# A change to a kernel

A Trainium2 kernel in raw Bass. Each change is traced through the code before it is run; then its result is given, and at the end why.

## The kernel

This version passes the check below. Parts that the changes do not touch are left out, as marked.

~~~python
from contextlib import ExitStack
import concourse.bass as bass
from concourse import mybir
import numpy as np
P = 128
N, E = 6250, 100000
F, S, V = 160, 64, 32
NB = -(-N // P)
NBE = NB + NB % 2
NN = NB * P
EC = -(-E // P)
EN = EC * P
SW = 2 * P
W = (EN + NB * (SW - 1)) // SW
W = -(-W // 20) * 20
Q = -(-W // P)
R0, R1 = 8, 32
RZ = R1 + V
CH = 17
PIECES = EC // CH
assert PIECES * CH == EC and PIECES % 2 == 0
EARLY = 10
A0 = F + 6 * V + F
RH = 3 * V + F
XU = 3 * V + A0
TM = S + 3 * V + 3 * V
TW = TM + 3 * V
PSLOTS, TSLOTS = 10, 5
PAIRS = W // 2
PTURNS = PAIRS // PSLOTS
# ... lines 31 to 35 left out
assert PTURNS * PSLOTS == PAIRS and PSLOTS % TSLOTS == 0 and PSLOTS % 2 == 0
GZ = 2 * F + 2 * S
KC = A0 // P
HG = -(-NB // 4)
assert KC * P == A0
WB = 0
WT = KC * F
WU = WT + TM + 3 * V
WF = WU + F
WG = WF + 2 * F
W110 = WG + GZ
WC = W110 + 8 * S
WS = WC + V
C_ID, C_TRI, C_ONE, C_IOTA, C_WIN = 0, P, 2 * P, 3 * P, 4 * P
# ... lines 50 to 52 left out
def program(nc, xin, rec0, rec1, key0, key1, wsmall, wscale, wbig, const, out):
    f32, i32 = mybir.dt.float32, mybir.dt.int32
    ALU, ACT, AX = mybir.AluOpType, mybir.ActivationFunctionType, mybir.AxisListType
    ds = bass.ds
    ctx = ExitStack()
    with ctx:
        ctx.enter_context(nc.allow_non_contiguous_dma(reason="short tables"))
        def sb(name, shape, dt=f32):
            return ctx.enter_context(nc.sbuf_tensor(name, shape, dt))
        def sem(name):
# ... lines 63 to 69 stand in the diff
        baseD = [nc.dram_tensor(f"bases{l}", [1, Q * P], f32).ap() for l in range(2)]
        acc = sb("acc", [P, NB * A0])
        acc1 = acc[:, 0:NB * F]
        hS = sb("hS", [P, NB, F])
        RW = (TSLOTS * XU + 2 * P) * 4
        room = sb("room", [P, RW])
        ws = sb("ws", [P, WS])
# ... lines 77 to 80 left out
        srec = sb("srec", [P, 2, CH * R1], i32)
        spos = sb("spos", [P, 2, CH], i32)
        keyp = sb("keyp", [P, TSLOTS, 4])
        tab = sb("tab", [P, LEAD + W], i32)
        ps = ctx.enter_context(nc.psum_tensor("ps", [P, 8, 512], f32))
        ident, tri, ones, iota = (cst[:, c:c + P] for c in (C_ID, C_TRI, C_ONE, C_IOTA))
# ... lines 87 to 95 left out
        dummy = [early(DUM * r).bitcast(i32) for r in (R0, R1)]
# ... lines 97 to 107 left out
        pos_ready, pos_stored = sem("pos_ready"), sem("pos_stored")
# ... lines 109 to 118 left out
        piece = [[sem(f"piece{l}{h}") for h in range(2)] for l in range(2)]
        sent = [[sem(f"sent{l}{h}") for h in range(2)] for l in range(2)]
# ... lines 121 to 128 left out
        added = [sem(f"added{l}") for l in range(2)]
        added_first = [sem(f"added_first{l}") for l in range(2)]
        attr_in, attr_t, attr_c, gate_mm, gate_done = sem("attr_in"), sem("attr_t"), sem("attr_c"), sem("gate_mm"), sem("gate_done")
        rwz_clear = sem("rwz_clear")
        e_mul, z_sum, v_add, s_add, msg = sem("e_mul"), sem("z_sum"), sem("v_add"), sem("s_add"), sem("msg")
        wbig_in, u_x_in = sem("wbig_in"), sem("u_x_in")
        agg_c, agg_t, agg_t_sb, agg_mm, agg_sb = sem("agg_c"), sem("agg_t"), sem("agg_t_sb"), sem("agg_mm"), sem("agg_sb")
        h_t, h_t_sb, z1_mm, z1_used = sem("h_t"), sem("h_t_sb"), sem("z1_mm"), sem("z1_used")
        u_norm, u_fin, g_made = sem("u_norm"), sem("u_fin"), sem("g_made")
        w000_scaled = sem("w000_scaled")
        z0_prod, z0_t, z0_t_sb, z0_mm = sem("z0_prod"), sem("z0_t"), sem("z0_t_sb"), sem("z0_mm")
# ... lines 140 to 150 stand in the diff
        at[0] = 0
        def part(words):
            at[0] += words
            assert at[0] <= RW
            return room[:, at[0] - words:at[0]]
        at[0] = 0
# ... lines 157 to 168 left out
        u0s = part(P)
        x1b = [part(3 * V) for _ in range(2)]
        cT = [acc[:, A0:A0 + 512], part(512)]
        o1, o1s = acc[:, 0:12 * V], acc[:, 12 * V:15 * V]
        st6, mv, jk = (acc[:, 15 * V + o:15 * V + o + k] for o, k in ((0, 6), (8, 4), (12, 1)))
        rwf = rwz.rearrange("p s c r -> p (s c r)")
# ... lines 175 to 182 stand in the diff
            assert at[0] <= NB * A0
            return acc[:, at[0] - words:at[0]]
        tb = late(TSLOTS * 4 * TW).rearrange("p (s c f) -> p s c f", s=TSLOTS, c=4)
        oh1 = late(TSLOTS * 4 * P).rearrange("p (s c f) -> p s c f", s=TSLOTS, c=4)
        sc = late(2 * 4 * F).rearrange("p (s c f) -> p s c f", s=2, c=4)
        mg = late(2 * 4 * F).rearrange("p (s c f) -> p s c f", s=2, c=4)
        gt = late(2 * 4 * F).rearrange("p (s c f) -> p s c f", s=2, c=4)
        mq = late(2 * 4 * 6 * V).rearrange("p (s c f) -> p s c f", s=2, c=4)
        azt = late(2 * 2 * P).rearrange("p (s f) -> p s f", s=2)
# ... lines 192 to 209 stand in the diff
            with loop(eng, 1, PTURNS - 1) as it:
                for s in range(PSLOTS):
                    one(it, s)
            for s in range(PSLOTS):
                one(PTURNS - 1, s)
        def at_least(eng, sem, value):
            if not isinstance(value, int) or value > 0:
                eng.wait_ge(sem, value)
        def pairs(eng, node):
            node(0, 0, first=True)
            node(1, 1)
            with loop(eng, 1, (NB - 1) // 2) as i:
# ... lines 222 to 226 left out
        def store_positions(sp, l, part):
            lo, hi = ((0, EARLY * CH), (EARLY * CH, EC))[part]
            sp.wait_ge(pos_ready, 2 * l + part + 1)
            sp.dma_start(posD[l][:, lo:hi], posi[:, lo:hi].bitcast(i32)).then_inc(pos_stored, 16)
        def fill(eng, l):
            eng.wait_ge(dummy_ready, l + 1)
            r = (R0, R1)[l]
            eng.dma_start(eD[l].rearrange("(p n m) r -> p n (m r)", p=P, m=DUM),
                          dummy[l].rearrange("p (o f) -> p o f", o=1).to_broadcast((P, FILLS, DUM * r))).then_inc(filled[l], 16)
        def send(sp, part):
            def one(j, h, first):
                k = j * 2 + h
                if not first:
                    sp.wait_ge(sent[0][h], j * (16 * CH))
                sp.dma_start(spos[:, h, :], posD[0][:, ds(k * CH, CH)]).then_inc(piece[0][h], 16)
                sp.dma_start(srec[:, h, 0:CH * R0], rec0[:, ds(k * (CH * R0), CH * R0)]).then_inc(piece[0][h], 16)
            sp.wait_ge(pos_stored, 16 * (part + 1))
# ... lines 244 to 246 left out
            with loop(sp, *((1, EARLY // 2), (EARLY // 2, PIECES // 2))[part]) as j:
                for h in range(2):
                    one(j, h, False)
        def load_tables(sp, l):
            sp.wait_ge(tabs_stored, 32 * (l + 1))
            if l == 1:
                sp.wait_ge(added[0], PAIRS)
# ... lines 254 to 256 left out
            for h in range(2):
                sp.wait_ge(sent[l][h], 16 * CH * (PIECES // 2))
        def records(sp, l, rw, used):
            def one(it, h):
                at_least(sp, used, it * PSLOTS + (h - 1) * HALF)
                sp.dma_start(rw[:, h * HALF:(h + 1) * HALF, :, :].rearrange("p s (w c) r -> p (s w) (c r)", w=2),
                             eD[l][ds((it * 2 + h) * (HALF * 2 * SW), HALF * 2 * SW), :].rearrange("(q p c) r -> p q (c r)", p=P, c=2)
# ... lines 264 to 266 left out
            with loop(sp, 1, PTURNS) as it:
                for h in range(2):
                    one(it, h)
        def nodes_io(sp):
            def rows(b):
                sp.wait_ge(t_sb, b + 1)
                sp.dma_start(tD[ds(b * P, P), :], tS).then_inc(u_t_out, 16)
            def one(b, first):
                if not first:
                    sp.wait_ge(y_done, b)
# ... lines 277 to 284 stand in the diff
            rows(NB - 1)
        @block.sync
        def _(sp):
            sp.dma_start(keys.bitcast(i32), key0).then_inc(in_key[0], 16)
            sp.dma_start(cst[:, :], const).then_inc(in_c, 16)
            fill(sp, 0)
            sp.dma_start(xs, xin.rearrange("(b p) f -> p b f", p=P)).then_inc(in_x, 16)
            sp.dma_start(ws[:, :], wsmall).then_inc(in_ws, 16)
# ... lines 293 to 304 left out
            store_tables(1)
            load_tables(sp, 0)
            records(sp, 0, rw0, summed[0])
            sp.wait_ge(summed[0], PAIRS)
            sp.dma_start(room[:, 0:S * S // 2 + V * V], wbig).then_inc(wbig_in, 16)
            nodes_io(sp)
# ... lines 311 to 329 stand in the diff
                    pool.wait_ge(piece[l][h], (j + 1) * 32)
                    pool.sem_inc(pool_go, 1)
                    for k in range(CH):
                        nc.gpsimd.indirect_dma_start(
# ... lines 334 to 350 stand in the diff
                        one(j - 1, 1)
                        fetch(j, 1, False)
                        one(j, 0)
                    one(PIECES // 2 - 1, 1)
                    for h in range(2):
                        pool.wait_ge(sent[l][h], 16 * CH * (PIECES // 2))
                else:
                    with loop(pool, 0, PIECES // 2) as j:
                        for h in range(2):
                            one(j, h)
            def rows_of(table, dst, idx, done):
                nc.gpsimd.indirect_dma_start(out=dst, out_offset=None, in_=table,
                                             in_offset=bass.IndirectOffsetOnAxis(ap=idx, axis=0)).then_inc(done, 16)
            def gather0(it, s):
# ... lines 365 to 367 left out
                at_least(pool, summed[0], q - TSLOTS + 1)
# ... lines 369 to 371 left out
            def gather1(it, s):
                q = it * PSLOTS + s
                if s % HALF == 0:
                    pool.wait_ge(rec_in[1][s // HALF], (it + 1) * 16)
                at_least(pool, v_add, q - TSLOTS + 1)
                pool.sem_inc(pool_go, 1)
                for c in range(4):
# ... lines 379 to 390 stand in the diff
            v = nc.vector
            class Steps:
                def __init__(self, s, start=0):
                    self.s, self.n, self.start = s, 0, start
                def inc(self, ins):
                    self.n += 1
# ... lines 397 to 401 left out
            for l, r in ((0, R0), (1, R1)):
                c.link(v.memset(dummy[l], 0))
                v.memset(dummy[l].rearrange("p (m r) -> p m r", r=r)[:, :, 1:2], 2 * NN).then_inc(dummy_ready, 1)
            def ranks(l):
                dve.wait_ge(in_key[l], 16)
                if l:
                    dve.wait_ge(pos_stored, 32)
# ... lines 409 to 412 left out
                for b in range(NBE):
                    dve.wait_ge(dv_cnt[l], b + 1)
                    v.tensor_scalar(eq[0], blkf, iota[:, ds(b, 1)], 0.0, ALU.is_equal, ALU.add,
                                    accum_out=cnt[:, ds(b, 1)]).then_inc(dv_cnt[l], 1)
# ... lines 417 to 422 left out
                c.link(v.tensor_scalar(nwin, tot, float(SW - 1), None, ALU.add))
# ... lines 424 to 426 left out
                c.link(v.tensor_tensor_scan(wend, ones[:, 0:NBE], nwin, 0.0, ALU.mult, ALU.add))
                c.link(v.tensor_tensor(exc, wend, nwin, ALU.subtract))
                c.link(v.tensor_scalar(exc, exc, float(SW), -1.0, ALU.mult, ALU.add))
                c.link(v.tensor_tensor(off, exc, ps[:, 0, 0:NBE], ALU.add))
                steps = 1
                for part, (lo, hi) in enumerate(((0, EARLY * CH), (EARLY * CH, EC))):
# ... lines 433 to 435 left out
                    for j in range(NBE // 2):
                        for h in range(2):
# ... lines 438 to 440 left out
                            v.tensor_tensor_scan(run[h][:, 0:m], ones[:, 0:1].to_broadcast((P, m)), eq[h][:, 0:m],
                                                 off[:, ds(b, 1)], ALU.mult, ALU.add).then_inc(dv_rank[l], 1)
                            dve.wait_ge(dv_rank[l], k + 1)
                            v.tensor_scalar(eq[1 - h][:, 0:m], blkf[:, lo:hi], iota[:, ds(b + 1, 1)], None,
                                            ALU.is_equal).then_inc(dv_rank[l], 1)
                            v.copy_predicated(rank[:, lo:hi], eq[h][:, 0:m].bitcast(i32), run[h][:, 0:m]).then_inc(dv_rank[l], 1)
                            if part == 0:
                                v.tensor_copy(off[:, ds(b, 1)], run[h][:, m - 1:m]).then_inc(dv_rank[l], 1)
# ... lines 449 to 452 left out
                for q in range(Q):
                    i = cst[:, C_WIN + q:C_WIN + q + 1]
                    c.link(v.tensor_scalar(mask[:, 0:NB], wend[:, 0:NB], i, None, ALU.is_le))
                    c.link(v.tensor_reduce(wb_[:, q:q + 1], mask[:, 0:NB], AX.X, ALU.add))
# ... lines 457 to 463 left out
            c.link(v.tensor_tensor(ws[:, :], ws[:, :], scl, ALU.mult))
            dve.wait_ge(in_x, 16)
            for b in range(NB):
                v.bn_stats(stats[:, ds(b, 1), :].rearrange("p b s -> p (b s)"),
                           xs[:, ds(b, 1), :].rearrange("p b s -> p (b s)")).then_inc(dv_bn, 1)
            dve.wait_ge(dv_bn, NB)
            me, mo, ve, vo = (stats[:, :, k:k + 1].rearrange("p b s -> p (b s)") for k in (1, 4, 2, 5))
            c.link(v.tensor_tensor(mean, me, mo, ALU.add))
# ... lines 472 to 474 left out
            c.link(v.tensor_tensor(var, ve, vo, ALU.add))
            c.link(v.tensor_scalar(var, var, 1.0 / F, EPS, ALU.mult, ALU.add))
            v.tensor_tensor(var, var, tmpn, ALU.add).then_inc(var_ready, 1)
# ... lines 478 to 481 left out
            c.link(v.tensor_tensor(hS[:, :, :], xs, over(mean), ALU.subtract))
            c.link(v.tensor_tensor(hS[:, :, :], hS[:, :, :], over(rstd), ALU.mult))
            v.tensor_scalar(hS[:, :, :], hS[:, :, :], 0.0, None, ALU.max).then_inc(h_ready, 1)
            ranks(1)
            dve.wait_ge(pos_stored, 64)
# ... lines 487 to 494 left out
            def one_hot(dst, key, n):
                return v.tensor_tensor(dst, iota.rearrange("p (o f) -> p o f", o=1).to_broadcast((P, n, P)),
                                       key.rearrange("p (c o) -> p c o", o=1).to_broadcast((P, n, P)), ALU.is_equal)
            def blocks_of(pair, n):
                _, numbers = nc.values_load_multi_w_load_instructions(
                    tab[0:1, ds(pair * 2 + LEAD, 2 * n)], engines=(mybir.EngineType.DVE,), min_val=0, max_val=NB - 1,
                    skip_runtime_bounds_check_because="the table's numbers are clamped to NB - 1 where they are made")
                return numbers
            def add0(q, s, w, block):
                if w == 0:
                    dve.wait_ge(summed[0], q + 1)
                    at_least(dve, added[0], q)
                else:
                    dve.wait_ge(added_first[0], q + 1)
                a = acc[:, ds(block * A0, A0)]
                v.tensor_tensor(a, a, ps[:, 2 * (s % 2) + w, :], ALU.add).then_inc((added_first, added)[w][0], 1)
            numbers0 = [None] * HALF
            def edges0(it, s):
                q, t5 = it * PSLOTS + s, s % TSLOTS
                behind = not (isinstance(it, int) and it == 0 and s == 0)
# ... lines 515 to 521 left out
                if behind:
# ... lines 523 to 525 left out
                if behind:
                    add0(q - 1, s - 1, 1, numbers0[t5][1])
            pair_turns(dve, edges0)
            last_two = blocks_of(PAIRS - 1, 1)
            for w in range(2):
                add0(PAIRS - 1, PSLOTS - 1, w, last_two[w])
            dve.wait_ge(added[0], PAIRS)
            dve.wait_ge(wbig_in, 16)
            v.tensor_scalar(w000, w000, 5120.0 ** -0.5, None, ALU.mult).then_inc(w000_scaled, 1)
            U_DVE, U_FIN = 5, 7
            def finish(b, k, first=False):
                po = ps[:, 7, 0:F]
                if k == 0:
                    dve.wait_ge(u_x_in, (b + 1) * 16)
                    v.tensor_tensor(xb, xb, hS[:, ds(b, 1), :].rearrange("p b f -> p (b f)"), ALU.add).then_inc(u_fin, 1)
# ... lines 541 to 547 stand in the diff
                                           o1s.rearrange("p (k w) -> p k w", k=3), 1.0 / 64,
                                           po[:, S:F].rearrange("p (k w) -> p k w", k=3), ALU.mult, ALU.add).then_inc(u_fin, 1)
                    dve.wait_ge(u_fin, b * U_FIN + 1)
                    v.tensor_tensor(y[:, 0:S], po[:, 0:S], xb[:, 0:S], ALU.add).then_inc(u_fin, 1)
                elif k == 2:
                    dve.wait_ge(u_fin, b * U_FIN + 3)
                    v.tensor_tensor(y[:, S:F], y[:, S:F], xb[:, S:F], ALU.add).then_inc(y_done, 1)
                elif k == 3:
                    dve.wait_ge(y_done, b + 1)
# ... lines 557 to 562 left out
                elif k == 5:
                    dve.wait_ge(u_fin, b * U_FIN + 7)
                    v.tensor_scalar(mv[:, 2:3], mv[:, 1:2], EPS, None, ALU.add).then_inc(u_var, 1)
            def normalised(b, k):
# ... lines 567 to 569 left out
                elif k == 1:
                    dve.wait_ge(u_norm, b * 2 + 1)
                    v.tensor_scalar(hb, y, mv[:, 0:1], mv[:, 3:4], ALU.subtract, ALU.mult).then_inc(u_norm, 1)
                else:
                    dve.wait_ge(u_norm, b * 2 + 2)
                    v.tensor_scalar(hb, hb, 0.0, None, ALU.max).then_inc(h2_done, 1)
            def node(b, p, first=False):
# ... lines 577 to 581 left out
                def z0_product(j):
# ... lines 583 to 586 left out
                    v.tensor_tensor(pz[:, 512 * (j % 3):512 * (j % 3) + 512].rearrange("p (u v) -> p u v", v=S),
                                    hS[:, ds(b, 1), 8 * j:8 * j + 8].rearrange("p b (u o) -> p (b u) o", o=1).to_broadcast((P, 8, S)),
# ... lines 589 to 599 left out
                def g_sum(half):
                    dve.wait_ge(g_made, b * 2 + half + 1)
                    v.tensor_tensor(pz[:, 0:512], pz[:, 0:512], pz[:, 512:1024], ALU.add).then_inc(g_done, 1)
# ... lines 603 to 611 left out
                def out1_sum(u):
                    dve.wait_ge(z1_used, b * 4 + u + 1)
                    n.inc(v.tensor_reduce(o1[:, u * 3 * V:(u + 1) * 3 * V], mb.rearrange("p (c j) -> p c j", j=16), AX.X, ALU.add))
                def behind(part, k):
                    if not first:
                        part(b - 1, k)
                dve.wait_ge(agg_sb, b + 1)
                g_product(0)
                behind(finish, 0)
                g_sum(0)
                out1(0)
                if not first:
                    finish(b - 1, 1, isinstance(b, int) and b == 1)
                out1_sum(0)
                behind(finish, 2)
                g_product(1)
                behind(finish, 3)
                g_sum(1)
                out1(1)
                behind(finish, 4)
                out1_sum(1)
                behind(finish, 5)
                z0_product(0)
                z0_product(1)
                behind(normalised, 0)
                out1(2)
                behind(normalised, 1)
                z0_product(2)
                behind(normalised, 2)
# ... lines 641 to 648 left out
                if not first:
                    dve.wait_ge(y_done, b)
                after(4)
                n.inc(v.tensor_reduce(o1s, o1.rearrange("p (u c) -> p c u", u=4), AX.X, ALU.add))
                assert n.n == U_DVE, n.n
            pairs(dve, node)
            for k in range(6):
                finish(NB - 1, k)
# ... lines 657 to 663 stand in the diff
                if w == 0:
                    dve.wait_ge(summed[1], q + 1)
                    at_least(dve, added[1], q)
                else:
                    dve.wait_ge(added_first[1], q + 1)
                a = acc1[:, ds(block * F, F)]
                v.tensor_tensor(a, a, ps[:, 4 + s % 2, w * F:w * F + F], ALU.add).then_inc((added_first, added)[w][1], 1)
            def vectors(q, s):
                t2 = s % 2
                dve.wait_ge(scaled[1], q + 1)
                v.tensor_tensor(mg[:, t2, :, S:F], mq[:, t2, :, 0:3 * V], sc[:, t2, :, S:F], ALU.add).then_inc(v_add, 1)
            def scalars(q, s):
                t2 = s % 2
                dve.wait_ge(gate_done, q + 1)
                v.tensor_tensor(mg[:, t2, :, 0:S].rearrange("p (w c) u -> p w c u", w=2),
                                ps[:, 2 * t2:2 * t2 + 2, 2 * F:GZ].rearrange("p w (c u) -> p w c u", c=2),
                                sc[:, t2, :, 0:S].rearrange("p (w c) u -> p w c u", w=2), ALU.add).then_inc(s_add, 1)
# ... lines 681 to 684 left out
            def edges1(it, s):
                q, t2, t5 = it * PSLOTS + s, s % 2, s % TSLOTS
                start = isinstance(it, int) and it == 0
# ... lines 688 to 692 left out
                at_least(dve, v_add, q - 1)
# ... lines 694 to 698 left out
                at_least(dve, attr_t, q - 1)
                v.tensor_reduce(rwz[:, t2, :, R1:RZ], mq[:, t2, :, 3 * V:6 * V].rearrange("p c (v d) -> p c v d", d=3),
                                AX.X, ALU.add).then_inc(z_sum, 1)
# ... lines 702 to 711 left out
            last_six = blocks_of(PAIRS - 3, 3)
            for k in (3, 2, 1):
                for w in range(2):
                    add1(PAIRS - k, PSLOTS - k, w, last_six[2 * (3 - k) + w])
                if k == 3:
                    vectors(PAIRS - 1, PSLOTS - 1)
# ... lines 718 to 737 stand in the diff
            fill(act, 1)
            act.wait_ge(var_ready, 1)
            a.activation(tmpn, var, ACT.Sqrt).then_inc(std_ready, 1)
            act.wait_ge(pos_ready, 1)
            act.dma_start(keys.bitcast(i32), key1).then_inc(in_key[1], 16)
            act.wait_ge(h_ready, 1)
            rows = hD.rearrange("(b p) f -> p b f", p=P)
            act.dma_start(rows[:, :, 3 * V:6 * V], hS[:, :, S:F]).then_inc(h_stored, 16)
            act.dma_start(rows[:, :, 6 * V:RH], hS[:, :, 0:S]).then_inc(h_stored, 16)
            for g in range(HG):
                n = min(4, NB - 4 * g)
                act.wait_ge(x0_t, g + 1)
                at_least(act, c_mm, g - 1)
                a.activation(x0T[g % 2][0:S, 0:n * P], ps[0:S, 1 + g % 2, 0:n * P], ACT.Copy).then_inc(x0_t_sb, 1)
                act.wait_ge(c_mm, g + 1)
                a.activation(hC[:, 4 * g:4 * g + n, :].rearrange("p b (w k) -> p b w k", k=3),
                             ps[:, 3 + g % 2, 0:n * V].rearrange("p (b w o) -> p b w o", b=n, o=1).to_broadcast((P, n, V, 3)),
                             ACT.Copy).then_inc(c_sb, 1)
            act.wait_ge(c_sb, HG)
            act.dma_start(rows[:, :, 0:3 * V], hC).then_inc(h_stored, 16)
            def dist(it, s):
# ... lines 759 to 761 left out
                at_least(act, built[0], q - TSLOTS + 1)
                for w in range(2):
                    last = a.activation(keyp[:, t5, 2 * w:2 * w + 2], rw0[:, s, 2 * w:2 * w + 2, 1:2].rearrange("p c o -> p (c o)"),
                                        ACT.Identity, bias=base[:, ds(q * 2 + w, 1)])
                last.then_inc(key_done[0], 1)
                act.wait_ge(row_in[0][t5], (it * (PSLOTS // TSLOTS) + s // TSLOTS + 1) * 64)
                for c in range(4):
                    last = a.activation(xu[:, t5, c, RH + 6 * V:XU], xu[:, t5, c, 3 * V:RH], ACT.Copy,
                                        scale=rw0[:, s, c, 5:6].bitcast(f32))
                last.then_inc(scaled[0], 1)
            act.wait_ge(tab_in, 48)
            pair_turns(act, dist)
            def copy_sums(b, first=False):
                h = hS[:, ds(b, 1), :].rearrange("p b f -> p (b f)")
# ... lines 776 to 778 left out
                a.activation(ab, acc[:, ds(b * A0, A0)], ACT.Copy).then_inc(agg_c, 1)
                a.activation(cat[:, S:2 * S], h[:, 0:S], ACT.Copy)
                act.wait_ge(agg_t, b + 1)
                a.activation(aT, ps[:, 5, :], ACT.Copy).then_inc(agg_t_sb, 1)
            def copy_aggregates(b, p, first=False):
                act.wait_ge(agg_mm, b + 1)
                a.activation(cat[:, 0:S], ps[:, 5, 0:S], ACT.Copy)
# ... lines 786 to 788 left out
                h = hS[:, ds(b, 1), :].rearrange("p b f -> p (b f)")
                a.activation(x1b[p].rearrange("p (k u) -> p u k", k=3), h[:, S:F].rearrange("p (u k) -> p u k", k=3), ACT.Copy)
                a.activation(aS[p], ps[:, 5, 0:F], ACT.Copy).then_inc(agg_sb, 1)
            def copy_factors(b, p):
                act.wait_ge(h_t, b + 1)
                a.activation(catT[p], ps[:, 6, 0:P], ACT.Copy)
                a.activation(x1T[p][0:3 * V, :], ps[0:3 * V, 6, P:2 * P], ACT.Copy).then_inc(h_t_sb, 1)
            def std(b):
                act.wait_ge(u_var, b + 1)
                a.activation(mv[:, 2:3], mv[:, 2:3], ACT.Sqrt).then_inc(u_std, 1)
            def copy_h2(b):
# ... lines 800 to 811 stand in the diff
                def g_copy(half):
                    act.wait_ge(g_t, b * 2 + half + 1)
                    if not first:
                        act.wait_ge(z0_mm, b * 8)
                    a.activation(gT[:, half * 512:half * 512 + 512], ps[:, 4, :], ACT.Copy).then_inc(g_t_sb, 1)
                def z0_copy(j):
# ... lines 818 to 820 left out
                    a.activation(cT[j % 2], ps[:, 2 + j % 2, :], ACT.Copy).then_inc(z0_t_sb, 1)
                if not last:
                    copy_sums(b + 1)
                g_copy(0)
                if not last:
                    copy_aggregates(b + 1, 1 - p, first)
                g_copy(1)
                if not last:
# ... lines 829 to 833 left out
                for j in range(8):
# ... lines 835 to 837 left out
                    if j == 5 and not first:
                        copy_rows(b - 1, isinstance(b, int) and b == 1)
                copy_halves(b, first)
            def copy_halves(b, first=False):
# ... lines 842 to 844 left out
                a.activation(u0s, ps[:, 4, 0:P], ACT.Copy).then_inc(u0_c, 1)
            act.wait_ge(added[0], PAIRS)
# ... lines 847 to 853 left out
            def attributes(it, s):
# ... lines 855 to 857 left out
                at_least(act, attr_t, q - 1)
                a.activation(rwz[:, t2, :, 6:23], rw1[:, s, :, 6:23].bitcast(f32), ACT.Copy).then_inc(attr_in, 1)
                at_least(act, built[1], q - TSLOTS + 1)
                for w in range(2):
                    last = a.activation(keyp[:, t5, 2 * w:2 * w + 2], rw1[:, s, 2 * w:2 * w + 2, 1:2].rearrange("p c o -> p (c o)"),
                                        ACT.Identity, bias=base[:, ds(q * 2 + w, 1)])
                last.then_inc(key_done[1], 1)
            def scales(it, s):
                q, t2, t5 = it * PSLOTS + s, s % 2, s % TSLOTS
                act.wait_ge(row_in[1][t5], (it * (PSLOTS // TSLOTS) + s // TSLOTS + 1) * 64)
                at_least(act, s_add, q - 1)
                for c in range(4):
                    last = a.activation(sc[:, t2, c, :], tb[:, t5, c, 0:F], ACT.Copy, scale=rw1[:, s, c, 2:3].bitcast(f32))
                last.then_inc(scaled[1], 1)
            def edges1(it, s):
                q, t2 = it * PSLOTS + s, s % 2
                more = not (isinstance(it, int) and it == PTURNS - 1 and s == PSLOTS - 1)
                ahead = it + (s + 1) // PSLOTS, (s + 1) % PSLOTS
                act.wait_ge(attr_t, q + 1)
                at_least(act, gate_mm, q - 1)
                a.activation(azt[:, t2, :], ps[:, 6 + t2, 0:2 * P], ACT.Copy).then_inc(attr_c, 1)
                if more:
                    attributes(*ahead)
                act.wait_ge(gate_mm, q + 1)
                at_least(act, msg, q - 1)
                a.activation(gt[:, t2, :, :].rearrange("p (w c) f -> p w (c f)", w=2), ps[:, 2 * t2:2 * t2 + 2, 0:2 * F],
                             ACT.Sigmoid).then_inc(gate_done, 1)
                if more:
                    scales(*ahead)
            act.wait_ge(tab_in, 96)
            act.wait_ge(rwz_clear, 1)
# ... lines 889 to 900 stand in the diff
            def flip(dst, src):
                return t.matmul(dst, src, ident, start=True, stop=True)
            def turn(dst, src):
                return t.transpose(dst, src, ident)
            pe.wait_ge(in_c, 16)
            def offsets(l):
# ... lines 907 to 912 left out
            def x0_flips(g):
                at_least(pe, x0_t_sb, g - 1)
                for b in range(4 * g, min(4 * g + 4, NB)):
                    last = flip(ps[0:S, 1 + g % 2, (b - 4 * g) * P:(b - 4 * g + 1) * P], hS[:, b, 0:S])
                last.then_inc(x0_t, 1)
            def c_rows(g):
                pe.wait_ge(x0_t_sb, g + 1)
                at_least(pe, c_sb, g - 1)
                for k in range(min(4, NB - 4 * g)):
                    last = t.matmul(ps[:, 3 + g % 2, k * V:(k + 1) * V], x0T[g % 2][0:S, k * P:(k + 1) * P], ws[0:S, WC:WC + V],
                                    start=True, stop=True)
                last.then_inc(c_mm, 1)
            x0_flips(0)
            for g in range(HG):
                if g + 1 < HG:
# ... lines 928 to 930 left out
            def sums(it, s):
# ... lines 932 to 934 left out
                at_least(pe, added[0], q - 1)
                for w in range(2):
                    for cc in range(2):
                        last = t.matmul(ps[:, 2 * (s % 2) + w, :], oh[:, s % 2, 2 * w + cc, :], xu[:, t5, 2 * w + cc, 3 * V:XU],
                                        start=(cc == 0), stop=(cc == 1))
                last.then_inc(summed[0], 1)
            pair_turns(pe, sums)
            pe.wait_ge(added[0], PAIRS)
            pe.wait_ge(wbig_in, 16)
            def sums_t(b):
                pe.wait_ge(agg_c, b + 1)
                for k in range(KC):
                    last = turn(ps[:, 5, k * P:k * P + P], ab[:, k * P:k * P + P])
                last.then_inc(agg_t, 1)
            def aggregate(b):
                pe.wait_ge(agg_t_sb, b + 1)
                for k in range(KC):
                    last = t.matmul(ps[:, 5, 0:F], aT[:, k * P:(k + 1) * P], ws[:, WB + k * F:WB + (k + 1) * F],
                                    start=(k == 0), stop=(k == KC - 1))
                last.then_inc(agg_mm, 1)
            def factors_t(b, p):
                pe.wait_ge(agg_sb, b + 1)
                turn(ps[:, 6, 0:P], cat)
                turn(ps[0:3 * V, 6, P:2 * P], x1b[p]).then_inc(h_t, 1)
            def h2_flips(b):
                pe.wait_ge(h2_done, b + 1)
                turn(ps[:, 5, 0:P], hb[:, 0:P])
                turn(ps[0:V, 5, P:2 * P], hb[:, P:F]).then_inc(h2_t, 1)
# ... lines 963 to 969 stand in the diff
                lo = (S, 0)[u % 2]
                t.matmul(ps[:, u % 2, :], catT[p][lo:lo + S, :], w1x1[lo:lo + S, (u // 2) * 512:(u // 2) * 512 + 512],
                         start=True, stop=True).then_inc(z1_mm, 1)
            def halves(b):
                pe.wait_ge(u0_c, b + 1)
                t.matmul(ps[:, 7, 0:S], u0s, cst[:, C_PAIR:C_PAIR + S], start=False, stop=True).then_inc(u0_mm, 1)
            def node(b, p, first=False):
                last_block = isinstance(b, int) and b == NB - 1
                def g_turned(half):
# ... lines 979 to 981 left out
                    for c in range(4):
                        for k in (0, 2):
                            last = t.matmul(ps[:, 4, c * P:c * P + P], pz[:, k * 512 + c * P:k * 512 + c * P + P], ident,
                                            start=(k == 0), stop=(k == 2))
                    last.then_inc(g_t, 1)
                def z0_turned(j):
# ... lines 988 to 990 left out
                    for c in range(4):
                        last = turn(ps[:, 2 + j % 2, c * P:c * P + P], pz[:, 512 * (j % 3) + c * P:512 * (j % 3) + c * P + P])
                    last.then_inc(z0_t, 1)
                def z0_product(j):
                    pe.wait_ge(z0_t_sb, b * 8 + j + 1)
                    for c in range(4):
                        m = j * 4 + c
                        h = m % 2 * S
                        last = t.matmul(ps[h:h + S, 4, 0:P], w000[:, m * S:(m + 1) * S], cT[j % 2][:, c * P:c * P + P],
                                        start=False, stop=(m >= 30))
                    last.then_inc(z0_mm, 1)
                if not last_block:
                    if not first and not (isinstance(b, int) and b == 1):
                        pe.wait_ge(t_sb, b - 1)
# ... lines 1005 to 1013 left out
                else:
                    pe.wait_ge(t_sb, b - 1)
# ... lines 1016 to 1020 left out
                if not first:
                    pe.wait_ge(y_done, b)
                t.matmul(ps[:, 7, S:F], x1T[p][0:3 * V, :], ws[0:3 * V, WU + S:WU + F], start=True, stop=True)
                t.matmul(ps[:, 7, 0:S], catT[p][S:P, :], ws[S:P, WU:WU + S], start=True, stop=False)
                pe.wait_ge(g_t_sb, b * 2 + 2)
                for k in range(8):
                    h = k % 2 * S
                    t.matmul(ps[h:h + S, 4, 0:P], ws[:, W110 + k * S:W110 + (k + 1) * S], gT[:, k * P:(k + 1) * P],
# ... lines 1029 to 1053 left out
            pe.wait_ge(t_sb, NB - 1)
            h2_flips(NB - 1)
            rows(NB - 1)
            def sums1(q, s):
                pe.wait_ge(msg, q + 1)
                at_least(pe, added[1], q - 1)
                for w in range(2):
                    for cc in range(2):
                        last = t.matmul(ps[:, 4 + s % 2, w * F:w * F + F], oh1[:, s % TSLOTS, 2 * w + cc, :], mg[:, s % 2, 2 * w + cc, :],
                                        start=(cc == 0), stop=(cc == 1))
                last.then_inc(summed[1], 1)
            def edges1(it, s):
                q, t2 = it * PSLOTS + s, s % 2
                start = isinstance(it, int) and it == 0
# ... lines 1068 to 1071 left out
                at_least(pe, attr_c, q - 1)
                for w in range(2):
                    last = flip(ps[:, 6 + t2, w * P:(w + 1) * P], rwz[:, t2, 2 * w:2 * w + 2, :].rearrange("p c r -> p (c r)"))
                last.then_inc(attr_t, 1)
                pe.wait_ge(attr_c, q + 1)
                at_least(pe, s_add, q - 1)
                for w in range(2):
                    last = t.matmul(ps[:, 2 * t2 + w, 0:GZ], azt[:, t2, w * P:(w + 1) * P], ws[:, WG:WG + GZ], start=True, stop=True)
                last.then_inc(gate_mm, 1)
            pe.wait_ge(t_sb, NB)
# ... lines 1082 to 1099 stand in the diff
    c[:, C_ID:C_ID + P] = np.eye(P)
    c[:, C_TRI:C_TRI + P] = np.triu(np.ones((P, P)), 1)
    c[:, C_ONE:C_ONE + P] = 1.0
    c[:, C_IOTA:C_IOTA + P] = np.arange(P)
    c[:, C_WIN:C_WIN + Q] = np.arange(Q * P).reshape(Q, P).T
    c[:, C_PAIR:C_PAIR + S] = np.tile(np.eye(S), (P // S, 1))
    return c
def place(ws, w000, w011, w101, w110, lm0, lm1, m000, m011, m101, m110, lu0, lu1, ss, sv, vs, vv, rad, bias, ls, lv, one_c=None):
# ... lines 1108 to 1117 left out
    ws[0:S, WC:WC + V] = m011
    for k in range(KC):
        ws[:, WB + k * F:WB + (k + 1) * F] = full[k * P:(k + 1) * P]
    def two(at, m, n):
        ws[:, at:at + n] = m[0:P]
        ws[0:V, at + n:at + 2 * n] = m[P:F]
    t = np.zeros((F, TM), np.float32)
# ... lines 1125 to 1128 left out
    ws[:, WT:WT + TM] = t[0:P]
    ws[0:V, WT + TM:WT + TM + 3 * V] = t[P:F, S:F]
    for c in range(2):
        ws[c * RZ + R1:(c + 1) * RZ, WG + 2 * F + c * S:WG + 2 * F + (c + 1) * S] = vv
    u = np.zeros((F, F), np.float32)
    u[0:S, 0:S] = lu0
    f = np.zeros((F, F), np.float32)
    f[0:S, 0:S] = ls
    for k in range(3):
        u[S + k * V:S + (k + 1) * V, S + k * V:S + (k + 1) * V] = lu1
        f[S + k::3, S + k::3] = lv
# ... lines 1140 to 1145 stand in the diff
    for c in range(8):
        ws[:, W110 + c * S:W110 + (c + 1) * S] = w110[c * P:(c + 1) * P]
def kernel(**inputs):
    import numpy as _np
    import concourse.bacc as _bacc
    from concourse import mybir as _mybir
    from concourse.bass_utils import run_bass_kernel_spmd as _run
    g = {k: _np.asarray(a) for k, a in inputs.items()}
    one = lambda shape, value: _np.full(shape, value, _np.float32)
    x = _np.zeros((NN, F), _np.float32)
    x[0:N] = g["x"]
    src = _np.full((EN,), NN - 1, _np.int32)
    dst = _np.full((EN,), NN - 1, _np.int32)
    src[0:E], dst[0:E] = g["src"], g["dst"]
    rec1 = _np.zeros((EN, R1), _np.int32)
    rec1[:, 0], rec1[:, 1] = src, dst
    rec1[0:E, 2:6] = g["edge_attr_4"].view(_np.int32)
    rec1[0:E, 6:22] = g["edge_attr_16"].view(_np.int32)
    rec1[:, 22] = _np.ones((EN,), _np.float32).view(_np.int32)
    rec0 = _np.zeros((EN, R0), _np.int32)
    rec0[:, 0], rec0[:, 1] = dst, src
# ... lines 1167 to 1183 left out
    arrays = {"x": x, "rec0": rec0.reshape(P, EC * R0), "rec1": rec1.reshape(P, EC * R1), "key0": src.reshape(P, EC),
              "key1": dst.reshape(P, EC), "wsmall": wsmall, "wscale": wscale, "wbig": wbig, "const": constants()}
    nc = _bacc.Bacc("TRN2", target_bir_lowering=False, num_devices=1)
    args = [nc.dram_tensor(f"in_{n}", arrays[n].shape, _mybir.dt.from_np(arrays[n].dtype), kind="ExternalInput").ap()
            for n in _ORDER]
    o = nc.dram_tensor("out_0", (NN, F), _mybir.dt.float32, kind="ExternalOutput").ap()
# ... lines 1190 to 1192 left out
~~~

## The check

Each version is built for the chip and then run in the instruction-level simulator with its race detector on. The run must end, and the outputs must be finite and agree with the reference within bounds. A version can fail by a data race, a semaphore race, a deadlock, NaN or inf, wrong values, a read of memory that it has not written, or a refusal by the build. The simulator fills memory that was never written with NaN and refuses most reads of bytes that still belong to an earlier tile.

## Change 1, to the kernel above

~~~diff
--- before.py
+++ after.py
@@ -63,7 +63,6 @@
             return ctx.enter_context(nc.semaphore(name))
         hD = nc.dram_tensor("h_rows", [NN, RH], f32).ap()
         tD = nc.dram_tensor("t_rows", [NN, TW], f32).ap()
-        x2D = nc.dram_tensor("x2_rows", [NN, F], f32).ap()
         posD = [nc.dram_tensor(f"pos{l}", [P, EC], i32).ap() for l in range(2)]
         eD = [nc.dram_tensor(f"sorted{l}", [W * SW, r], i32).ap() for l, r in ((0, R0), (1, R1))]
         tabD = [nc.dram_tensor(f"windows{l}", [1, Q * P], i32).ap() for l in range(2)]
@@ -140,11 +139,10 @@
         u0_c, u0_mm = sem("u0_c"), sem("u0_mm")
         g_done, g_t, g_t_sb = sem("g_done"), sem("g_t"), sem("g_t_sb")
         y_done, u_var, u_std, h2_done = sem("y_done"), sem("u_var"), sem("u_std"), sem("h2_done")
-        h2_kept, h2_t, h2_t_sb, t_mm, t_sb = sem("h2_kept"), sem("h2_t"), sem("h2_t_sb"), sem("t_mm"), sem("t_sb")
+        h2_t, h2_t_sb, t_mm, t_sb = sem("h2_t"), sem("h2_t_sb"), sem("t_mm"), sem("t_sb")
         u_dve = sem("u_dve")
-        u_t_out, u_x2_out = sem("u_t_out"), sem("u_x2_out")
-        f_x_in = [sem(f"f_x_in{p}") for p in range(2)]
-        f_add, f_t, f_t_sb, f_mm = sem("f_add"), sem("f_t"), sem("f_t_sb"), sem("f_mm")
+        u_t_out = sem("u_t_out")
+        f_t, f_t_sb, f_mm = sem("f_t"), sem("f_t_sb"), sem("f_mm")
         f_done, f_out = sem("f_done"), [sem(f"f_out{p}") for p in range(2)]
         xu = room[:, 0:TSLOTS * 4 * XU].rearrange("p (s c f) -> p s c f", s=TSLOTS, c=4)
         oh = room[:, TSLOTS * 4 * XU:RW].rearrange("p (s c f) -> p s c f", s=2, c=4)
@@ -175,8 +173,7 @@
         hT, hb = rwf[:, 0:2 * P], rwf[:, 2 * P:2 * P + F]
         xb = rw0.rearrange("p s c r -> p (s c r)").bitcast(f32)[:, 0:F]
         tS = base[:, 0:TW]
-        fh, fT, fo, fx = ([room[:, (2 * k + p) * 256:(2 * k + p) * 256 + n] for p in range(2)]
-                          for k, n in ((0, F), (1, 2 * P), (2, F), (3, F)))
+        fT, fo = ([room[:, (2 * k + p) * 640:(2 * k + p + 1) * 640] for p in range(2)] for k in range(2))
         at[0] = NB * F
         def late(words):
             at[0] += words
@@ -192,18 +189,6 @@
         rw1 = late(PSLOTS * 4 * R1).bitcast(i32).rearrange("p (s c r) -> p s c r", s=PSLOTS, c=4)
         def loop(eng, n0, n1):
             return eng.Fori(n0, n1)
-        def output_pairs(eng, ahead, behind):
-            ahead(0, 0, 0)
-            ahead(1, 1, 0)
-            behind(0, 0, 0)
-            with loop(eng, 1, (NB - 1) // 2) as i:
-                ahead(i * 2, 0, i)
-                behind(i * 2 - 1, 1, i - 1)
-                ahead(i * 2 + 1, 1, i)
-                behind(i * 2, 0, i)
-            ahead(NB - 1, 0, NB // 2)
-            behind(NB - 2, 1, NB // 2 - 1)
-            behind(NB - 1, 0, NB // 2)
         def pair_turns(eng, one):
             for s in range(PSLOTS):
                 one(0, s)
@@ -277,8 +262,6 @@
                 sp.dma_start(xb, xin[ds(b * P, P), :]).then_inc(u_x_in, 16)
                 if not first:
                     rows(b - 1)
-                sp.wait_ge(y_done, b + 1)
-                sp.dma_start(x2D[ds(b * P, P), :], y).then_inc(u_x2_out, 16)
             one(0, True)
             with loop(sp, 1, NB) as b:
                 one(b, False)
@@ -311,19 +294,21 @@
             sp.wait_ge(u_t_out, 16 * NB)
             load_tables(sp, 1)
             records(sp, 1, rw1, v_add)
-            sp.wait_ge(u_x2_out, 16 * NB)
-            def load(b, p, i):
-                at_least(sp, f_done, b - 1)
-                sp.dma_start(fx[p], x2D[ds(b * P, P), :]).then_inc(f_x_in[p], 16)
-            def store(b, p, i):
-                sp.wait_ge(f_done, b + 1)
-                sp.dma_start(out[ds(b * P, P), :], fo[p]).then_inc(f_out[p], 16)
-            sp.wait_ge(added[1], PAIRS)
-            output_pairs(sp, load, store)
-            sp.wait_ge(f_out[0], 16 * (NB - NB // 2))
-            sp.wait_ge(f_out[1], 16 * (NB // 2))
+            for g in range(HG):
+                b, n = 4 * g, min(4, NB - 4 * g)
+                sp.wait_ge(f_done, g + 1)
+                sp.dma_start(out[b * P:(b + n) * P, :].rearrange("(b p) f -> p b f", p=P),
+                             fo[g % 2][:, 0:n * F].rearrange("p (b f) -> p b f", f=F)).then_inc(f_out[g % 2], 16)
+            sp.wait_ge(f_out[0], 16 * (HG - HG // 2))
+            sp.wait_ge(f_out[1], 16 * (HG // 2))
         @block.gpsimd
         def _(pool):
+            def fetch(j, h, first):
+                k = j * 2 + h
+                if not first:
+                    pool.wait_ge(sent[1][h], j * (16 * CH))
+                pool.dma_start(spos[:, h, :], posD[1][:, ds(k * CH, CH)]).then_inc(piece[1][h], 16)
+                pool.dma_start(srec[:, h, 0:CH * R1], rec1[:, ds(k * (CH * R1), CH * R1)]).then_inc(piece[1][h], 16)
             def scatter(l, load):
                 r = (R0, R1)[l]
                 def one(j, h):
@@ -334,17 +319,6 @@
                             out=eD[l], out_offset=bass.IndirectOffsetOnAxis(ap=spos[:, h, k:k + 1], axis=0),
                             in_=srec[:, h, k * r:(k + 1) * r], in_offset=None).then_inc(sent[l][h], 16)
                 if load:
-                    def fetch(j, h, first):
-                        k = j * 2 + h
-                        if not first:
-                            pool.wait_ge(sent[l][h], j * (16 * CH))
-                        pool.dma_start(spos[:, h, :], posD[l][:, ds(k * CH, CH)]).then_inc(piece[l][h], 16)
-                        pool.dma_start(srec[:, h, 0:CH * r], rec1[:, ds(k * (CH * r), CH * r)]).then_inc(piece[l][h], 16)
-                    pool.wait_ge(pos_stored, 64)
-                    for h in range(2):
-                        pool.wait_ge(sent[0][h], 16 * CH * (PIECES // 2))
-                    fetch(0, 0, True)
-                    fetch(0, 1, True)
                     one(0, 0)
                     with loop(pool, 1, PIECES // 2) as j:
                         fetch(j, 0, False)
@@ -379,12 +353,15 @@
                     rows_of(tD, tb[:, s % TSLOTS, c, :], rw1[:, s, c, 0:1], row_in[1][s % TSLOTS])
             pool.wait_ge(filled[0], 16)
             scatter(0, False)
+            pool.wait_ge(pos_stored, 64)
+            for h in range(2):
+                pool.wait_ge(sent[0][h], 16 * CH * (PIECES // 2))
+                fetch(0, h, True)
             pool.wait_ge(h_stored, 48)
             pair_turns(pool, gather0)
             pool.wait_ge(filled[1], 16)
             scatter(1, True)
             pool.wait_ge(u_t_out, 16 * NB)
-            pool.wait_ge(u_x2_out, 16 * NB)
             pair_turns(pool, gather1)
         @block.vector
         def _(dve):
@@ -541,7 +518,7 @@
                 elif k == 1:
                     dve.wait_ge(u0_mm, b + 1)
                     if not first:
-                        dve.wait_ge(u_x2_out, b * 16)
+                        dve.wait_ge(t_mm, b)
                         dve.wait_ge(h2_done, b)
                     dve.wait_ge(u_dve, b * U_DVE + 5)
                     v.scalar_tensor_tensor(y[:, S:F].rearrange("p (w k) -> p k w", k=3),
@@ -657,7 +634,7 @@
             for k in range(3):
                 normalised(NB - 1, k)
             dve.wait_ge(tab_in, 96)
-            dve.wait_ge(h2_kept, NB)
+            dve.wait_ge(t_sb, NB)
             v.memset(rwz[:, :, :, :], 0.0).then_inc(rwz_clear, 1)
             c.link(v.memset(acc1, 0.0))
             def add1(q, s, w, block):
@@ -718,20 +695,15 @@
                     scalars(PAIRS - 1, PSLOTS - 1)
                     messages(PAIRS - 1, PSLOTS - 1)
             dve.wait_ge(added[1], PAIRS)
-            def total(b, p, i):
-                dve.wait_ge(f_mm, b + 1)
-                dve.wait_ge(f_x_in[p], i * 16 + 16)
-                at_least(dve, f_out[p], i * 16)
-                v.tensor_tensor(fo[p], ps[:, 6 + p, 0:F], fx[p], ALU.add).then_inc(f_done, 1)
-            def sum_h(b, p):
-                at_least(dve, f_t, b - 1)
-                v.tensor_tensor(fh[p], acc1[:, ds(b * F, F)], hS[:, ds(b, 1), :].rearrange("p b f -> p (b f)"),
-                                ALU.add).then_inc(f_add, 1)
-            def next_sum(b, p, i):
-                if not (isinstance(b, int) and b == NB - 1):
-                    sum_h(b + 1, 1 - p)
-            sum_h(0, 0)
-            output_pairs(dve, next_sum, total)
+            for g in range(HG):
+                b, n = 4 * g, min(4, NB - 4 * g)
+                dve.wait_ge(f_mm, g + 1)
+                at_least(dve, f_out[g % 2], g // 2 * 16)
+                for h in range((n + 1) // 2):
+                    m = min(2, n - 2 * h)
+                    last = v.tensor_tensor(fo[g % 2][:, 2 * h * F:(2 * h + m) * F], ps[:, 4 + 2 * (g % 2) + h, 0:m * F],
+                                           hS[:, b + 2 * h:b + 2 * h + m, :].rearrange("p b f -> p (b f)"), ALU.add)
+                last.then_inc(f_done, 1)
         @block.scalar
         def _(act):
             a = nc.scalar
@@ -800,12 +772,12 @@
                 act.wait_ge(h2_t, b + 1)
                 a.activation(hT[:, 0:P], ps[:, 5, 0:P], ACT.Copy)
                 a.activation(hT[0:V, P:2 * P], ps[0:V, 5, P:2 * P], ACT.Copy).then_inc(h2_t_sb, 1)
-                a.activation(hS[:, ds(b, 1), :].rearrange("p b f -> p (b f)"), hb, ACT.Copy).then_inc(h2_kept, 1)
             def copy_rows(b, first=False):
                 act.wait_ge(t_mm, b + 1)
                 if not first:
                     act.wait_ge(u_t_out, b * 16)
                 a.activation(tS[:, TM:TW], hb[:, S:F], ACT.Copy)
+                a.activation(hS[:, ds(b, 1), :].rearrange("p b f -> p (b f)"), ps[:, 6, TM:TM + F], ACT.Copy)
                 a.activation(tS[:, 0:TM], ps[:, 6, 0:TM], ACT.Copy).then_inc(t_sb, 1)
             def node(b, p, first=False):
                 last = isinstance(b, int) and b == NB - 1
@@ -889,12 +861,12 @@
             attributes(0, 0)
             scales(0, 0)
             pair_turns(act, edges1)
-            def sum_t(b, p, i):
-                act.wait_ge(f_t, b + 1)
-                at_least(act, f_mm, b - 1)
-                a.activation(fT[p][:, 0:P], ps[:, 4 + p, 0:P], ACT.Copy)
-                a.activation(fT[p][0:V, P:2 * P], ps[0:V, 4 + p, P:2 * P], ACT.Copy).then_inc(f_t_sb, 1)
-            output_pairs(act, sum_t, lambda b, p, i: None)
+            for g in range(HG):
+                n = min(4, NB - 4 * g)
+                act.wait_ge(f_t, g + 1)
+                at_least(act, f_mm, g - 1)
+                a.activation(fT[g % 2][:, 0:n * P], ps[:, 2 * (g % 2), 0:n * P], ACT.Copy)
+                a.activation(fT[g % 2][0:n * V, 4 * P:5 * P], ps[0:n * V, 2 * (g % 2) + 1, 0:P], ACT.Copy).then_inc(f_t_sb, 1)
         @block.tensor
         def _(pe):
             t = nc.tensor
@@ -963,7 +935,11 @@
             def rows(b):
                 pe.wait_ge(h2_t_sb, b + 1)
                 t.matmul(ps[:, 6, 0:TM], hT[:, 0:P], ws[:, WT:WT + TM], start=True, stop=False)
-                t.matmul(ps[:, 6, S:F], hT[0:V, P:2 * P], ws[0:V, WT + TM:WT + TM + 3 * V], start=False, stop=True).then_inc(t_mm, 1)
+                t.matmul(ps[:, 6, S:F], hT[0:V, P:2 * P], ws[0:V, WT + TM:WT + TM + 3 * V], start=False, stop=True)
+                x2 = ps[:, 6, TM:TM + F]
+                t.matmul(x2, ident, y, start=True, stop=False)
+                t.matmul(x2, hT[:, 0:P], ws[:, WF:WF + F], start=False, stop=False)
+                t.matmul(x2, hT[0:V, P:2 * P], ws[0:V, WF + F:WF + 2 * F], start=False, stop=True).then_inc(t_mm, 1)
             def z1(b, p, u, first=False):
                 if not first:
                     pe.wait_ge(z1_used, b * 4 + u - 1)
@@ -1082,18 +1058,29 @@
             pair_turns(pe, edges1)
             for k in (2, 1):
                 sums1(PAIRS - k, PSLOTS - k)
-            def product(b, p, i):
-                pe.wait_ge(f_t_sb, b + 1)
-                at_least(pe, f_done, b - 1)
-                t.matmul(ps[:, 6 + p, 0:F], fT[p][:, 0:P], ws[:, WF:WF + F], start=True, stop=False)
-                t.matmul(ps[:, 6 + p, 0:F], fT[p][0:V, P:2 * P], ws[0:V, WF + F:WF + 2 * F], start=False, stop=True).then_inc(f_mm, 1)
-            def sum_t(b, p, i):
-                pe.wait_ge(f_add, b + 1)
-                at_least(pe, f_t_sb, b - 1)
-                flip(ps[:, 4 + p, 0:P], fh[p][:, 0:P])
-                flip(ps[0:V, 4 + p, P:2 * P], fh[p][:, P:F]).then_inc(f_t, 1)
-            pe.wait_ge(gate_done, PAIRS)
-            output_pairs(pe, sum_t, product)
+            def sums_flipped(g):
+                n = min(4, NB - 4 * g)
+                a4 = acc1[:, 4 * g * F:(4 * g + n) * F].rearrange("p (b f) -> p b f", f=F)
+                at_least(pe, f_t_sb, g - 1)
+                for k in range(n):
+                    flip(ps[:, 2 * (g % 2), k * P:(k + 1) * P], a4[:, k, 0:P])
+                flip(ps[0:n * V, 2 * (g % 2) + 1, 0:P], a4[:, :, P:F]).then_inc(f_t, 1)
+            def outputs(g):
+                n = min(4, NB - 4 * g)
+                pe.wait_ge(f_t_sb, g + 1)
+                at_least(pe, f_done, g - 1)
+                for k in range(n):
+                    dst = ps[:, 4 + 2 * (g % 2) + k // 2, k % 2 * F:(k % 2 + 1) * F]
+                    t.matmul(dst, fT[g % 2][:, k * P:(k + 1) * P], ws[:, WF:WF + F], start=True, stop=False)
+                    last = t.matmul(dst, fT[g % 2][k * V:(k + 1) * V, 4 * P:5 * P], ws[k * V:(k + 1) * V, WF + F:WF + 2 * F],
+                                    start=False, stop=True)
+                last.then_inc(f_mm, 1)
+            pe.wait_ge(added[1], PAIRS)
+            sums_flipped(0)
+            for g in range(HG):
+                if g + 1 < HG:
+                    sums_flipped(g + 1)
+                outputs(g)
 _ORDER = ["x", "rec0", "rec1", "key0", "key1", "wsmall", "wscale", "wbig", "const"]
 def constants():
     c = np.zeros((P, CW), np.float32)
@@ -1140,6 +1127,8 @@
     ws[S:P, WU:WU + S] = u[0:S, 0:S]
     ws[0:3 * V, WU + S:WU + F] = u[S:F, S:F]
     two(WF, f, F)
+    for k in range(1, 4):
+        ws[k * V:(k + 1) * V, WF + F:WF + 2 * F] = f[P:F]
     for c in range(2):
         ws[c * RZ + 6:c * RZ + 22, WG + c * F:WG + (c + 1) * F] = rad.T
         ws[c * RZ + 22, WG + c * F:WG + (c + 1) * F] = bias
~~~

### Trace

1. The hunks, in order.
- DRAM `x2D` goes.
- Semaphores `h2_kept`, `u_x2_out`, `f_x_in`, `f_add` go.
- `fT`, `fo` become 640-word slots in `room`; `fh`, `fx` go.
- `output_pairs` goes.
- SP no longer stores `y`; it stores four blocks per DMA from `fo[g % 2]`, using `f_done` and `f_out`.
- Pool: `fetch` moves out of `scatter`; the first two layer-1 fetches (`spos`, `srec`, `piece[1]`) now precede `gather0`.
- DVE: `finish(b,1)` waits `t_mm`; the `rwz` memset waits `t_sb`; the final sum reads PSUM banks 4-7 and `hS`.
- ACT: `hS[b]` now comes from bank 6, columns `TM:TM+F`; the final copies read banks 0-3.
- PE: `rows` gains three matmuls; the final flips and products are grouped.
- `place` repeats the 32 tail rows of `f` at partitions 32-127.

2. Algebra. The old result was `y + (acc1 + h2) f`. Now `x2 = y + h2 f` goes to `hS`, and the end adds `acc1 f`. `t.matmul(x2, ident, y, ...)` gives `ident.T @ y = y`. The next two use the 128 leading and 32 tail features from `hT` against `WF` and `WF + F`. The sums are equal.

3. Bank 6 space. S=64, V=32, F=160, so TM=64+96+96=256 and TM+F=416, within 512 fp32. Does the second `start=True` damage the first group? The Trainium skill's PSUM page says that it clears bits of the whole bank, not data. The 0:TM group has already had its last matmul, so its values stay. The two later matmuls find the x2 bits set and add.

4. Bank 6 handoff. `t_mm` now sits on the last of five matmuls; `copy_rows` waits `t_mm >= b+1`, reads TM:TM+F, then 0:TM with `t_sb`. The TensorE page says matmuls complete in program order, and ACT is strict FIFO, so `t_sb` covers both reads. The next writers wait on `t_sb`, as `pe.wait_ge(t_sb, b - 1)` and, at the tail, `pe.wait_ge(t_sb, NB - 1)`. Lines between the node parts are left out; columns 256:416 lie in the same bank those waits already guard.

5. `y` read by PE. The read follows `h2_t_sb >= b+1`, hence `h2_t`, `h2_done` and `y_done`, so both halves of `y` are written. Is `y` overwritten too early? `finish(b,1)` waits `t_mm >= b`, so `rows(b-1)` has read it. Trips: b=0 skips; b=1 waits 1; b=48 waits 48. Can this wait lock? The preceding wait `u0_mm >= b+1` needs `u0_c`, issued by ACT in `copy_halves(b)` after `copy_rows(b - 1)`, which itself waited `t_mm >= b`. The new wait is already met then. It closes.

6. `hS[b]` written later. Its node-phase readers for block b are the DVE products, ACT `copy_sums`/`copy_aggregates` and `finish(b, 0)`; all precede `y_done` for b, which precedes `h2_done`, `h2_t` and `t_mm`. `hb` is read by `copy_rows(b-1)` before `u0_c` for b, and `normalised(b,1)` comes after `u0_mm >= b+1`. So the lost `h2_kept` leaves no open overwrite among the printed lines.

7. Phase change. The memset of `rwz` overlays `hT` and `hb`. `dve.wait_ge(t_sb, NB)` covers the PE reads through `t_mm`, and ACT's reads of `hb`. Before it stands `tab_in >= 96`; SP's layer-1 tables need `u_t_out >= 16*NB`, which needs `t_sb`, not the memset. No cycle. The same wait also makes every `hS` write visible to DVE's final sum.

8. Pool move. Does `pos_stored >= 64` before `gather0` lock? DVE runs `ranks(1)` before `edges0` and itself has `dve.wait_ge(pos_stored, 64)` there; no gather is needed for it. `spos` and `srec` are reused only after `sent[0][h] >= 16*17*23`. The first `one(0,0)` still waits `piece[1][0] >= 32`, two DMAs of 16. In the loop j=1 `fetch(1,0)` waits `sent[1][0] >= 272`, and j=22 waits 5984; the trip counts are unchanged. Whether an unprinted view overlays `srec` during `gather0` cannot be seen; `srec` and `spos` are declared as tensors of their own.

9. `room`. XU=96+512=608, RW=(5*608+256)*4=13184 words; the four slots end at 2560. `fT` uses 0:512 and 512:640; `fo` uses 640=4*160. The first ACT write follows `f_t`, which follows `added[1] >= PAIRS`; node-phase users are behind `t_sb >= NB`.

10. Group loop. NB=49, HG=13. For g=0, flips write bank 0 columns 0:512 and bank 1 partitions 0:128. g=1 uses banks 2 and 3. g=2 waits `f_t_sb >= 1`, so banks 0 and 1 have been read. ACT at g=2 waits `f_mm >= 1`, so products of group 0 have read `fT[0]`. Products at g=2 wait `f_done >= 1`, so DVE has read banks 4 and 5. DVE at g=2 waits `f_out[0] >= 16`, at g=3 `f_out[1] >= 16`, at g=12 `f_out[0] >= 96` (groups 0,2,4,6,8,10). The last group has n=1: ACT copies 32 partitions, DVE runs h=0 with m=1. SP ends on 16*7 and 16*6: seven even and six odd groups. `f_done` sits on the last add; the DVE queue is strict FIFO.

11. Lock test: PE issues flips(g+1) before outputs(g). Flips(2) waits for ACT group 0, which has no `f_mm` wait. ACT group 2 needs outputs(0), issued just before flips(2)'s next neighbours: the order is flips 0, flips 1, outputs 0, flips 2, outputs 1. Nothing waits forward.

12. Entry to the group loop. Banks 0-3 were read by ACT's sigmoid and DVE `scalars`, both before `msg`, then `summed[1]`, then `added[1]`. Banks 6 and 7 were read into `azt` before `gate_mm`. Banks 4 and 5 were read by the adds themselves. The new `pe.wait_ge(added[1], PAIRS)` covers them all and `acc1`.

13. Operand legality. The tail product takes `fT[k*V:(k+1)*V]` and `ws` at the same start, 0/32/64/96, K=32; the TensorE page lists all four starts. Do different row tiles collide in one bank? Between tail products k and k+1 stands a K=128 matmul covering all rows, so two 32-row tiles never run side by side. The tail flip's stationary operand is `a4[:, :, P:F]`, steps 160 and 1, 128 columns; its partitions come from dim 0. Output partition is block*32 + feature, matching row k*V+j of the repeated weights. Whether the builder takes that two-step stationary pattern is the least certain point; the Trainium skill gives multi-dimensional patterns as ordinary.

14. Weights. `place` puts `f[P:F]` at rows 32k. The columns WF+F..WF+2F have no other printed tenant at those rows. `ws` is multiplied by `scl`; the body that fills `wscale` is left out, but `place` taking `ls` and `lv` fits a second call with scales, which would repeat them too.

15. PSUM extents in the final sum: m*F is 320 of 512. The second block's `start=True` in a bank comes after the first block's group ended. DVE reads one PSUM input and one SBUF input, which is legal.

16. Weighing. No race, lock or wrong index was found. The riskiest new access is PE's read of `y`, closed by `dve.wait_ge(t_mm, b)`; next come the base-96 and strided stationary operands. The forecast is that the version passes.

Verdict before the run: it passes the check (chance of passing: 84 in 100).

### Result

The version was refused by the build.

~~~text
AssertionError: matmul: the stationary operand (lhsT) lowers to [[25088, 128], [160, 4], [1, 32]], which must be a [K, M] pattern with exactly one free dimension (got 3 dims including the partition dim); slice or rearrange lhsT so its free dims merge (the compiler back end: "RHS AP can only have one free dimension")
  line 870, in program: @block.tensor
  line 1079, in _: sums_flipped(0)
  line 1067, in sums_flipped: flip(ps[0:n * V, 2 * (g % 2) + 1, 0:P], a4[:, :, P:F]).then_inc(f_t, 1)
  line 874, in flip: return t.matmul(dst, src, ident, start=True, stop=True)
~~~

## Trying a fix

The message refuses `flip(ps[0:n * V, 2 * (g % 2) + 1, 0:P], a4[:, :, P:F])`, reached from `sums_flipped(0)`. `flip` passes its second argument as the stationary operand. Its pattern is 128 partitions of row NB * A0 = 49 * 512 = 25088 words, 4 blocks at step F = 160, then V = 32 words at step 1. Since 160 is not 32, the two free dims cannot merge, and one is allowed. The change brought this line in; step 13 doubted it and then accepted it. A repair can supply stationary operands with one free dim and keep block k's tails at partitions k * V, where `outputs` reads them. Four flips of 32 columns, one per quadrant, do so without a packing copy or new semaphore. The other new stationary operands, `ident`, `hT`, `a4[:, k, 0:P]` and `fT` slices, have one free dim.

~~~diff
--- before.py
+++ after.py
@@ -1065,5 +1065,7 @@
                 for k in range(n):
                     flip(ps[:, 2 * (g % 2), k * P:(k + 1) * P], a4[:, k, 0:P])
-                flip(ps[0:n * V, 2 * (g % 2) + 1, 0:P], a4[:, :, P:F]).then_inc(f_t, 1)
+                for k in range(n):
+                    last = flip(ps[k * V:(k + 1) * V, 2 * (g % 2) + 1, 0:P], a4[:, k, P:F])
+                last.then_inc(f_t, 1)
             def outputs(g):
                 n = min(4, NB - 4 * g)
~~~

Each tail flip now has one free dim of 32 words. Its `start=True` clears only the written quadrant, so the four results stand together in bank 1 or 3. `f_t` still rises once per group, on the last matmul, and matmuls complete in order, so every wait keeps its count. The new risk is an output at partition 96; the tail products at row 96, never built so far, are another. Both starts are legal tile positions, so a pass is likely. Chance of passing: 82 in 100.

The patched version failed with a data race.

~~~text
PsumBankConflict: PSUM bank conflict (core 0): PE WRITE(ps) and the earlier PE WRITE(ps) both use PSUM bank 4, partitions 0-31, and nothing orders them: the earlier instruction is PE instruction #8248 and engine PE is only synchronized with PE instructions through #8238. PSUM collision: two Tensor Engine matmuls from different row tiles (stationary operands at SBUF partitions 0 and 32, tiling mode 32x128) write the same PSUM bank quadrant (partitions 0-127 and 0-127) without ordering. The PE array runs different row tiles of one tiling mode concurrently; on trn2 this is NRT error 1004 (PSUM_COLLISION) at 4 or more fp32 columns per matmul and silently wrong sums at 1-2 columns. Order the two with a semaphore wait, or put them on different banks. (neuron-cc's scheduler fences such pairs, in a pass concourse does not run; Tile serializes the accesses to each PSUM bank.)
[cut]
~~~

### A second try, on top of the first

The first fault is gone: the build passes and the flips run. A second fault shows, which the refusal hid and the first forecast missed. In `outputs(0)`, k = 0 takes its tail from `fT[g % 2][0:32]` and k = 1 from partitions 32:64. Both write bank 4, as k // 2 is 0 for both. They are different 32x128 row tiles with no semaphore wait between them; the check does not count the K=128 matmul between them, which step 13 relied on, as ordering them. The repair needs one row tile per bank or a wait. Tails at partitions 0:V give one row tile and add no wait: four blocks fill 4 * P = 512 columns of the tail bank, and a slot grows to 8 * P words.

~~~diff
--- before.py
+++ after.py
@@ -174,5 +174,5 @@
         xb = rw0.rearrange("p s c r -> p (s c r)").bitcast(f32)[:, 0:F]
         tS = base[:, 0:TW]
-        fT, fo = ([room[:, (2 * k + p) * 640:(2 * k + p + 1) * 640] for p in range(2)] for k in range(2))
+        fT, fo = ([room[:, (2 * k + p) * 8 * P:(2 * k + p + 1) * 8 * P] for p in range(2)] for k in range(2))
         at[0] = NB * F
         def late(words):
@@ -867,5 +867,5 @@
                 at_least(act, f_mm, g - 1)
                 a.activation(fT[g % 2][:, 0:n * P], ps[:, 2 * (g % 2), 0:n * P], ACT.Copy)
-                a.activation(fT[g % 2][0:n * V, 4 * P:5 * P], ps[0:n * V, 2 * (g % 2) + 1, 0:P], ACT.Copy).then_inc(f_t_sb, 1)
+                a.activation(fT[g % 2][0:V, 4 * P:(4 + n) * P], ps[0:V, 2 * (g % 2) + 1, 0:n * P], ACT.Copy).then_inc(f_t_sb, 1)
         @block.tensor
         def _(pe):
@@ -1066,5 +1066,5 @@
                     flip(ps[:, 2 * (g % 2), k * P:(k + 1) * P], a4[:, k, 0:P])
                 for k in range(n):
-                    last = flip(ps[k * V:(k + 1) * V, 2 * (g % 2) + 1, 0:P], a4[:, k, P:F])
+                    last = flip(ps[0:V, 2 * (g % 2) + 1, k * P:(k + 1) * P], a4[:, k, P:F])
                 last.then_inc(f_t, 1)
             def outputs(g):
@@ -1075,5 +1075,5 @@
                     dst = ps[:, 4 + 2 * (g % 2) + k // 2, k % 2 * F:(k % 2 + 1) * F]
                     t.matmul(dst, fT[g % 2][:, k * P:(k + 1) * P], ws[:, WF:WF + F], start=True, stop=False)
-                    last = t.matmul(dst, fT[g % 2][k * V:(k + 1) * V, 4 * P:5 * P], ws[k * V:(k + 1) * V, WF + F:WF + 2 * F],
+                    last = t.matmul(dst, fT[g % 2][0:V, (4 + k) * P:(5 + k) * P], ws[0:V, WF + F:WF + 2 * F],
                                     start=False, stop=True)
                 last.then_inc(f_mm, 1)
@@ -1130,6 +1130,4 @@
     ws[0:3 * V, WU + S:WU + F] = u[S:F, S:F]
     two(WF, f, F)
-    for k in range(1, 4):
-        ws[k * V:(k + 1) * V, WF + F:WF + 2 * F] = f[P:F]
     for c in range(2):
         ws[c * RZ + 6:c * RZ + 22, WG + c * F:WG + (c + 1) * F] = rad.T
~~~

Every tail product now uses the row tile at partition 0, as the tail products of `rows` do, so no two row tiles meet in banks 4 to 7. Tail flips fill exactly one bank, and each group is complete before the next `start=True`. The four slots end at 4096 of 13184 words, behind the same waits, and no semaphore count changes. The repeated weight rows have no reader left and go. The main risk is a further fault that the cut message hides. Chance of passing: 90 in 100.

The patched version passed the check.

The passing run confirms both repairs together on the simulator's check, not on a chip. The patch cures the fault without a wait. It gives up the single four-block tail flip and the repeated weight rows, and ACT copies `n * P` tail columns where it copied P. The grouped stores, sums and products stay. "Tail flips fill exactly one bank" holds for n = 4; the last group, n = 1, fills 128 columns. The larger slots reach from word 2560 to word 4096 of `room`, and lines 157 to 168, which lay out other views there, are left out; that nothing else still uses those words rests on the waits named in step 9 and on the passing run.

## Why change 1 failed

The rule that decides the refusal is the build's own: a stationary operand is a [K, M] pattern with exactly one free dimension. Before the change, each flip took one block of `fh[p]`, so `fh[p][:, P:F]` was a single run.

The run of the first patch adds a second rule: two matmuls from different row tiles of one tiling mode may not write one PSUM bank quadrant unless something orders them. It comes from the check's message, and the Trainium skill's PSUM page has it too. Before the change, `product` took every tail from `fT[p][0:V, P:2 * P]`, which is one row tile, so the question did not arise.

On a chip. The build refuses this version, so no program exists and nothing reaches a chip.

The trace in hindsight. Step 13 went wrong twice. It called the builder's acceptance of "steps 160 and 1" the least certain point, and then closed it with "the Trainium skill gives multi-dimensional patterns as ordinary". The SBUF page describes operands with several later dims in general; the build holds a matmul's stationary operand to one free dim. The printed code gave the shape in full.

Step 13 also held that a K=128 matmul between the tail products keeps two row tiles from running side by side. That rests on issue order, and the check did not accept it: the first patch was stopped by this pair. Step 16 carries the miss on: it reports no race and forecasts a pass. It named the base-96 operand as a risk, but the reported pair is at partitions 0 and 32.

Step 11's phrase "outputs(0), issued just before flips(2)'s next neighbours" is muddled, though the order it then lists is right.

To carry over. When a change batches several blocks into one matmul or flip, write out the stationary operand's [step, count] list and check that its free dims merge into one. A slice of two or more columns that is narrower than the block stride, taken over several blocks, does not merge. When it spreads the blocks over partitions instead, list the row tile and the PSUM bank of each product: two row tiles of one tiling mode on one bank quadrant need a wait or an explicit drain between them, and issue order is not one. Different banks, or a single row tile for all the products, avoid the need.
